# A change to a kernel

A Trainium2 kernel in raw Bass. Each change is traced through the code before it is run; then its result is given, and at the end why.

## The inputs

From the reference program:

~~~python
kernel_name = 'mk_adaln_d2_jaxref_r4_6d753e'
~~~

The reference program's inputs, by name, type and shape:

~~~text
L0_attn_X: float32 [2, 2048, 256]
L0_attn_W_q: float32 [256, 256]
L0_attn_W_k: float32 [256, 256]
L0_attn_W_v: float32 [256, 256]
L0_attn_W_o: float32 [256, 256]
L0_ffn_gate_w: float32 [8, 256]
L0_ffn_expert_w: float32 [8, 256, 256]
L0_c: float32 [2, 256]
L0_wmod: float32 [256, 1536]
L1_attn_key: float32 [512, 4, 256]
L1_attn_value: float32 [512, 4, 256]
L1_attn_u_w: float32 [512, 256]
L1_attn_u_b: float32 [512]
L1_attn_v_w: float32 [512, 256]
L1_attn_v_b: float32 [512]
L1_attn_o_w: float32 [256, 512]
L1_attn_o_b: float32 [256]
L1_attn_pos: float32 [8, 511]
L1_attn_zero: float32 [8, 1]
L1_attn_neg: float32 [8, 511]
L1_ffn_ln_w: float32 [256]
L1_ffn_Wg: float32 [256, 8]
L1_ffn_bg: float32 [8]
L1_ffn_W1a: float32 [8, 256, 1024]
L1_ffn_b1a: float32 [8, 1024]
L1_ffn_W1b: float32 [8, 256, 1024]
L1_ffn_b1b: float32 [8, 1024]
L1_ffn_W2: float32 [8, 1024, 256]
L1_ffn_b2: float32 [8, 256]
L1_c: float32 [2, 256]
L1_wmod: float32 [256, 1536]
~~~

## The kernel

This version passes the check below. Parts that the changes do not touch are left out, as marked.

~~~python
from contextlib import ExitStack
import numpy as np
import concourse.bass as bass
from concourse import mybir
F32 = mybir.dt.float32
BF16 = mybir.dt.bfloat16
I32 = mybir.dt.int32
U32 = mybir.dt.uint32
F32R = mybir.dt.float32r
ACT = mybir.ActivationFunctionType
ALU = mybir.AluOpType
AX = mybir.AxisListType
B, T, D = 2, 2048, 256
NTOK = B * T
P = 128
KT = D // P
CH = 512
TPC = CH // P
NCH = NTOK // CH
CPS = T // CH
NT = NTOK // P
H0, DH = 16, 16
HG = 4
NS = B * H0 // HG
JT = T // P
VW = 32
SPLIT = 3
Q_PARTS = (0, 0, 1, 1, 0, 2)
K_PARTS = (0, 1, 0, 1, 2, 0)
QROWS = DH * len(Q_PARTS)
EPS = 1e-5
MASKED = -1e30
# ... lines 33 to 37 left out
ST = 512
SPT = ST // P
# ... lines 40 to 46 left out
REGION = NTOK + ST
NSLOT = E1 * REGION + ST
ZW = SPT * D
# ... lines 50 to 53 left out
    def __init__(self, engine, sem, start=0):
        self.engine, self.sem, self.start, self.n = engine, sem, start, 0
    def add(self, instruction):
        instruction.then_inc(self.sem, 1)
        self.n += 1
# ... lines 59 to 63 left out
def first(i):
    return isinstance(i, int) and i == 0
def at(i, step, n):
    return slice(i * step, i * step + n) if isinstance(i, int) else bass.ds(i * step, n)
class Mem:
    of_stage, cleared = [], []
    def __init__(self, nc, stack):
        self.nc, self.stack = nc, stack
    def sb(self, name, shape, dt=F32):
        return self.stack.enter_context(self.nc.sbuf_tensor(name, shape, dt))
    def ps(self, name, shape, dt=F32):
        return self.stack.enter_context(self.nc.psum_tensor(name, shape, dt))
    def sem(self, name):
        taken = self.nc.alloc_semaphore(name)
        Mem.of_stage.append(taken)
        return taken
SA, CA, GA, SB_, CB, GB = range(6)
def modulation(nc, a, k):
    with ExitStack() as stack:
        m = Mem(nc, stack)
        wm = m.sb("wm", [P, 2, KT, 6 * D])
        cT = m.sb("cT", [P, 2, KT, B])
# ... lines 86 to 92 stand in the diff
        product, copied, own = m.sem("mod_product"), m.sem("mod_copied"), m.sem("mod_own")
        x_loaded = [m.sem(f"x_loaded{b}") for b in range(B)]
        LOADS = 6
        with nc.Block() as block:
            @block.gpsimd
            def _(pool):
                for b in range(B):
                    pool.dma_start(k.x[:, b * JT:(b + 1) * JT, :],
                                   a["x"][b * T:(b + 1) * T, :].rearrange("(t p) d -> p t d", p=P)).then_inc(x_loaded[b], 16)
            @block.sync
            def _(sp):
                sp.dma_start(cT[:, 0, :, :], a["cT0"]).then_inc(loaded, 16)
                sp.dma_start(cT[:, 1, :, :], a["cT1"]).then_inc(loaded, 16)
# ... lines 106 to 112 stand in the diff
                act.wait_ge(loaded, 16 * LOADS)
                nc.scalar.activation(silu_c[:, :, :, :], cT[:, :, :, :], ACT.Silu).then_inc(c_ready, 1)
                n = 0
                for layer in range(2):
                    for b in range(B):
                        for half in range(3):
                            act.wait_ge(product, n + 1)
                            nc.scalar.activation(
                                k.mods[layer][:, b, 2 * half:2 * half + 2, :],
                                pm[:, n % 2, :].rearrange("p (s d) -> p s d", s=2), ACT.Copy).then_inc(copied, 1)
# ... lines 123 to 140 left out
            def _(dve):
                nc.vector.memset(ones[:, :], 1.0).then_inc(ones_set, 1)
                dve.wait_ge(ones_set, 1)
# ... lines 144 to 149 left out
                for b in range(B):
                    dve.wait_ge(x_loaded[b], 16)
                    with dve.Fori(b * JT, (b + 1) * JT) as t:
                        nc.vector.bn_stats(out=k.stats[:, at(t, 1, 1), :].rearrange("p o s -> p (o s)"),
                                           in_=k.x[:, at(t, 1, 1), :].rearrange("p o d -> p (o d)"))
# ... lines 155 to 161 stand in the diff
                        own_n.add(nc.vector.tensor_scalar(mods[:, :, which, :], mods[:, :, which, :], 1.0, None, ALU.add))
def guard_gates(nc, k, own, sign, mag):
    for mods in k.mods:
        for which in (GA, GB):
            gate = mods[:, :, which, :]
# ... lines 167 to 205 left out
def projections(nc, a, k):
    with ExitStack() as stack:
# ... lines 208 to 222 left out
        h_ready, turned, hT_high, hT_ready = m.sem("a_h_ready"), m.sem("a_turned"), m.sem("a_hT_high"), m.sem("a_hT_ready")
# ... lines 224 to 228 left out
        own, ones_set = m.sem("a_own"), m.sem("a_ones_set")
# ... lines 230 to 241 left out
        with nc.Block() as block:
# ... lines 243 to 267 left out
                def add(i, qk):
                    pool.wait_ge(qk_taken, 4 * i + 2 * qk + 2)
                    if not first(i):
                        pool.wait_ge(last_part, 2 * i + qk - 1)
                    nc.gpsimd.tensor_tensor(rem[:, qk, :, :], rot[:, qk, 0, :, :], rot[:, qk, 1, :, :],
                                            ALU.add).then_inc(rot_ready, 1)
# ... lines 274 to 330 left out
            def _(act):
# ... lines 332 to 342 left out
                def split(i, qk):
                    act.wait_ge(rot_ready, 2 * i + qk + 1)
                    if not first(i):
                        act.wait_ge(parts_stored[qk], 16 * SPLIT * i)
                    nc.scalar.activation(parts[:, qk, 0, :, :], rem[:, qk, :, :], ACT.Copy).then_inc(rounded, 1)
                    act.wait_ge(rem_ready, 2 * i + qk + 1)
                    nc.scalar.activation(parts[:, qk, 1, :, :], rem[:, qk, :, :], ACT.Copy).then_inc(rounded, 1)
# ... lines 350 to 356 left out
                for cols in columns:
                    nc.scalar.activation(w[:, HI, :, cols], raw[:, :, cols], ACT.Copy).then_inc(w_high, 1)
# ... lines 359 to 361 left out
            def _(pe):
                def turn(i):
# ... lines 364 to 370 left out
                    last.then_inc(turned, 1)
# ... lines 372 to 403 left out
UNITS = sum(TPC * (c + 1) for c in range(CPS))
NBUF = 3
# ... lines 406 to 429 stand in the diff
        o_taken, o_turned, att_ready = m.sem("o_taken"), m.sem("o_turned"), m.sem("att_ready")
# ... lines 431 to 446 stand in the diff
        assert (NS - 2) % NBUF == 0
        def ends_chunk(u):
            c, i, bank, hp = max_units[u]
            return (i, bank, hp) == (TPC - 1, c, HG // 2 - 1)
        def all_stages(engine, stage):
            stage(0, 0, True, 1)
            with engine.Fori(0, (NS - 2) // NBUF) as turn:
# ... lines 454 to 468 stand in the diff
                    src = k.qk_scr[qk, part][at(s, HG * DH, HG * DH), columns].rearrange("(h d) t -> d h t", h=HG)
                    engine.dma_start(dst[DH * g:DH * (g + 1), s % NBUF, :, columns], src).then_inc(loaded, 16)
        def load_values(engine, s, loaded):
            engine.dma_start(va[:, s % NBUF, :, :], k.v_scr[s, :, :, :]).then_inc(loaded, 16)
# ... lines 473 to 492 stand in the diff
                    n = CPS * s + c
                    sp.wait_ge(max_rows_ready, n + 1)
                    sp.dma_start(k.max_scr[c % 2], max_rows[:, c % 2, :]).then_inc(max_stored, 16)
                    sp.wait_ge(max_stored, 16 * n + 16)
                    if not first(n):
                        sp.wait_ge(max_placed, 16 * n)
                    sp.dma_start(qa[QROWS:QROWS + SPLIT, buf, :, c * CH:(c + 1) * CH],
                                 k.max_scr[c % 2].rearrange("(o h) t -> o h t", o=SPLIT)).then_inc(max_placed, 16)
                def stage(s, buf, more, loads):
                    for n in range(UNITS):
                        turned = maxima_turned_at(s, n, more)
# ... lines 504 to 506 left out
                load_stage(sp, 0, slice(T // 2, T), stage0_rest_loaded)
                load_values(sp, 0, stage0_rest_loaded)
                for c in range(2):
                    place(0, 0, c)
                all_stages(sp, stage)
            @block.tensor
            def _(pe):
# ... lines 514 to 662 stand in the diff
            def _(dve):
                def take_max(s, u):
# ... lines 665 to 671 stand in the diff
                    step = Count(dve, own, MAX_OWN * n)
                    dve.wait_ge(max_taken, NMAX * s + sum(ends_chunk(u) * (u + 1) for u in range(NMAX) if max_units[u][0] == c))
                    if not first(n):
                        dve.wait_ge(max_turned, n)
                    part = [max_parts[:, :, q, :].rearrange("p i h -> p h i") for q in range(SPLIT)]
                    step.step(nc.vector.tensor_reduce(out=row_max[:, :, :], in_=tile_max[:, :, :, 0:c + 1],
                                                      op=ALU.max, axis=AX.X))
                    step.step(nc.vector.tensor_scalar(part[0], row_max[:, :, :], -1.0, None, ALU.mult))
                    step.step(nc.vector.scalar_tensor_tensor(out=max_rest[:, :, :], in0=row_max[:, :, :], scalar=-1.0,
                                                             in1=part[0], op0=ALU.mult, op1=ALU.subtract))
# ... lines 682 to 692 stand in the diff
                        k.x[:, at(b * JT + c * TPC, 1, TPC), at(s % (H0 // HG), HG * DH, HG * DH)]
                        .rearrange("p u (h d) -> p u h d", h=HG),
                        o[:, :, :, 0:DH], recip[:, :, :].unsqueeze(3).to_broadcast([P, TPC, HG, DH]),
# ... lines 696 to 712 stand in the diff
                    take_max(0, u)
# ... lines 714 to 720 stand in the diff
        w = m.sb("wo", [P, KT, D])
        xin = m.sb("o_xin", [P, 2, TPC, D])
# ... lines 723 to 726 left out
        p_o = m.ps("o_po", [P, TPC, D])
        w_loaded, still_ready = m.sem("o_w_loaded"), m.sem("o_still_ready")
        x_loaded = [m.sem(f"o_x_loaded{n}") for n in range(2)]
        turned, aT_ready, product = m.sem("o_turned_"), m.sem("o_aT_ready"), m.sem("o_product")
        scaled, x1_ready = m.sem("o_scaled"), m.sem("o_x1_ready")
        with nc.Block() as block:
            @block.sync
            def _(sp):
                def load(i, par):
                    sp.dma_start(xin[:, par, :, :],
                                 a["x"][at(i, CH, CH), :].rearrange("(u p) d -> p u d", p=P)).then_inc(x_loaded[par], 16)
# ... lines 738 to 745 left out
            def _(act):
                def chunk(i):
                    if not first(i):
                        act.wait_ge(turned, i)
                    nc.scalar.activation(still[:, :, :], k.x[:, at(i, TPC, TPC), :], ACT.Copy).then_inc(still_ready, 1)
                    act.wait_ge(turned, i + 1)
                    if not first(i):
                        act.wait_ge(product, i)
                    nc.scalar.activation(aT[:, :, :], p_t[:, :, :], ACT.Copy).then_inc(aT_ready, 1)
# ... lines 755 to 758 left out
            def _(pe):
                def chunk(i):
# ... lines 761 to 765 left out
                    last.then_inc(turned, 1)
# ... lines 767 to 792 left out
def top1_experts(nc, a, k):
# ... lines 794 to 796 left out
    with ExitStack() as stack:
# ... lines 798 to 811 left out
        loaded = m.sem("c_loaded")
        w_high, w_ready = m.sem("c_w_high"), m.sem("c_w_ready")
        h_centered, h_scaled, h_ready = m.sem("c_h_centered"), m.sem("c_h_scaled"), m.sem("c_h_ready")
        turned, hT_high, hT_ready, gate_psum = m.sem("c_turned"), m.sem("c_hT_high"), m.sem("c_hT_ready"), m.sem("c_gate_psum")
        picked, onehot_ready, expert_psum = m.sem("c_picked"), m.sem("c_onehot_ready"), m.sem("c_expert_psum")
# ... lines 817 to 822 stand in the diff
            tile(1, 1, 2)
            with engine.Fori(1, NT // 2 - 1) as i:
# ... lines 825 to 830 left out
        with nc.Block() as block:
            @block.sync
            def _(sp):
                sp.dma_start(raw_gate[:, :, :], a["gateT"].rearrange("(k p) n -> p k n", p=P)).then_inc(loaded, 16)
# ... lines 835 to 840 stand in the diff
                    pool.wait_ge(h_centered, t + 1)
# ... lines 842 to 870 left out
            def _(act):
                def round_hT(t, par):
                    act.wait_ge(turned, t + 1)
                    nc.scalar.activation(hT[:, par, HI, :, :], p_t[:, :, :], ACT.Copy).then_inc(hT_high, 1)
                def tile(t, par, more):
# ... lines 876 to 880 left out
                    for e in range(HALF, E0):
                        act.wait_ge(expert_psum, BANKS * t + e // EPB + 1)
                        nc.scalar.activation(terms[:, e - HALF, :], p_e[:, e // EPB, (e % EPB) * D:(e % EPB + 1) * D],
                                             ACT.Copy, scale=onehot[:, par, e:e + 1]).then_inc(taken_act, 1)
                act.wait_ge(loaded, 16 * LOADS)
                nc.scalar.activation(gate[:, HI, :, :], raw_gate[:, :, :], ACT.Copy).then_inc(w_high, 1)
                for bank in range(BANKS):
                    nc.scalar.activation(bank_of(w, HI, bank), raw[:, :, bank * CH:(bank + 1) * CH], ACT.Copy).then_inc(w_high, 1)
# ... lines 889 to 891 left out
            def _(pe):
                def turn(t, par):
# ... lines 894 to 898 left out
                    last.then_inc(turned, 1)
# ... lines 900 to 910 left out
                def experts(t, par, bank):
                    if first(t):
                        pe.wait_ge(w_ready, bank + 2)
                    elif bank < BANKS // 2:
                        pe.wait_ge(taken_dve, HALF * (t - 1) + EPB * (bank + 1))
                    else:
                        pe.wait_ge(taken_act, HALF * (t - 1) + EPB * (bank - BANKS // 2 + 1))
# ... lines 918 to 930 left out
            def _(dve):
# ... lines 932 to 960 left out
                def tile(t, par, more):
# ... lines 962 to 971 left out
                    if more:
                        rest_of_hT(t + 1, 1 - par)
                    if not first(t):
# ... lines 975 to 980 stand in the diff
                center(1, 1)
# ... lines 982 to 985 left out
def layer1(nc, a, k):
    with ExitStack() as stack:
# ... lines 988 to 994 left out
        iota, later, ones = m.sb("r_iota", [P, E1]), m.sb("r_later", [P, P]), m.sb("r_ones", [P, P])
# ... lines 996 to 1021 left out
        count, nhalf, both = m.sb("r_count", [P, E1]), m.sb("r_nhalf", [P, E1]), m.sb("r_both", [P, 2, E1])
        ends, start = m.sb("r_ends", [P, 2, 2, E1]), m.sb("r_start", [P, 2, E1])
        base, tail_f = m.sb("r_base", [P, 2, E1]), m.sb("r_tail_f", [P, E1])
# ... lines 1025 to 1028 left out
        zeros = u_sb[:, 0, 0, :]
# ... lines 1030 to 1032 left out
        p_o = m.ps("d_po", [P, TPC, D])
# ... lines 1034 to 1043 left out
        turned, copied = m.sem("l_turned"), m.sem("l_copied")
# ... lines 1045 to 1067 left out
        with nc.Block() as block:
# ... lines 1069 to 1092 left out
            def _(pool):
# ... lines 1094 to 1096 left out
                def bias_rows(j):
# ... lines 1098 to 1100 left out
                    rows = h[:, j // B % 2, j % B, :, :]
# ... lines 1102 to 1247 left out
            def _(pe):
# ... lines 1249 to 1280 left out
                def scores(j):
                    if j == 0:
                        pe.wait_ge(small_loaded, 16 * SMALL_LOADS)
                    pe.wait_ge(copied, turn_no[2, j] + 1)
                    if j >= B:
                        pe.wait_ge(ranked, j // B)
                    for u in range(TPC):
                        for kt in range(KT):
                            last = nc.tensor.matmul(p_l[:, j % 2, u, :], zT[:, j % 2, kt, u * P:(u + 1) * P],
                                                    w_l[:, kt, :], start=kt == 0, stop=kt == KT - 1)
                    last.then_inc(logit_psum, 1)
# ... lines 1292 to 1333 left out
            def _(dve):
# ... lines 1335 to 1370 left out
                def weigh(j):
# ... lines 1372 to 1374 left out
                    rows = xn_all[:, rows_of(j), :]
# ... lines 1376 to 1400 left out
                def residual(c, n):
                    j = B * c + n
                    hh, x = h[:, c % 2, n, :, :], k.x[:, rows_of(j), :]
# ... lines 1404 to 1413 left out
                def spread(j):
                    rows = rows_of(j)
# ... lines 1416 to 1576 left out
def routed_experts(nc, a, k):
    with ExitStack() as stack:
# ... lines 1579 to 1595 left out
        turned, xT_high, xT_ready = m.sem("f_turned"), m.sem("f_xT_high"), m.sem("f_xT_ready")
# ... lines 1597 to 1606 left out
        def piece(q, one, two):
            which, n = pieces[q]
# ... lines 1609 to 1617 left out
        with nc.Block() as block:
            @block.sync
            def _(sp):
                def load(t):
                    size, par = SIZES[t], t % 2
                    if t:
                        sp.wait_ge(turned, t)
                    row = sp.value_load(k.rows[0:1, t:t + 1], min_val=0, max_val=NSLOT - ST)
                    sp.dma_start(x[:, 0:size // P, :], k.x_slots[bass.ds(row, size), :].rearrange("(u p) d -> p u d", p=P)
                                 ).then_inc(x_loaded, 16)
                    if t >= 2:
                        sp.wait_ge(w1_ready, PIECES1 * (t - 1))
                        sp.wait_ge(w2_ready, PIECES2 * (t - 1))
                    e = sp.value_load(k.owners[0:1, t:t + 1], min_val=0, max_val=E1 - 1)
                    for ab, src in enumerate((a["W1a"], a["W1b"])):
                        sp.dma_start(raw1[:, par, ab * KT:(ab + 1) * KT, :],
                                     src[bass.ds(e, 1), :, :].rearrange("o (k p) f -> p (o k) f", p=P)
                                     ).then_inc(w1_loaded[par], 16)
                    sp.dma_start(raw2[:, par, :, :], a["W2"][bass.ds(e, 1), :, :].rearrange("o (k p) d -> p (o k) d", p=P)
                                 ).then_inc(w2_loaded[par], 16)
                    if t >= 2:
                        sp.wait_ge(y_ready, t - 1)
                    sp.dma_start(b1[:, par, :], a["b1"][bass.ds(e, 1), :, :].rearrange("o p f -> (o p) f")
                                 ).then_inc(b_loaded[par], 16)
                    sp.dma_start(b2[:, par, :], a["b2"][bass.ds(e, 1), :].rearrange("o d -> (o d)").partition_broadcast(P)
                                 ).then_inc(b_loaded[par], 16)
# ... lines 1644 to 1851 left out
                    sp.wait_ge(stored[par], 16 * (NCH // 2))
class Kept:
# ... lines 1854 to 1860 stand in the diff
        self.spread, self.neghalf = m.sb("spread", [P, NT]), m.sb("neghalf", [P, NT])
# ... lines 1862 to 1867 left out
        self.owners, self.rows = m.sb("owners", [P, NTILES], I32), m.sb("rows", [P, NTILES], I32)
# ... lines 1869 to 1873 left out
        self.x_slots, self.y_slots = dram("x_slots", [NSLOT, D]), dram("y_slots", [NSLOT, D])
# ... lines 1875 to 1882 left out
    for sem in Mem.of_stage:
        nc.sync.sem_clear(sem)
    for sem in Mem.cleared:
# ... lines 1886 to 1910 left out
def lay_out(inputs):
# ... lines 1912 to 1940 left out
    table = np.concatenate([lin, np.multiply(lin, HT), experts * REGION, experts, experts])
    a["tile_table"] = np.tile(table.astype(np.float32), (P, 1))
    theta = np.power(np.float32(10000.0), np.float32(-2.0) * np.arange(DH // 2, dtype=np.float32) / np.float32(DH))
    angle = (np.arange(T, dtype=np.float32)[:, None] * theta[None, :]).T.repeat(2, axis=0)
# ... lines 1945 to 1952 stand in the diff
    from concourse.bass_utils import run_bass_kernel_spmd
# ... lines 1954 to 1961 left out
~~~

## The check

Each version is built for the chip and then run in the instruction-level simulator with its race detector on. The run must end, and the outputs must be finite and agree with the reference within bounds. A version can fail by a data race, a semaphore race, a deadlock, NaN or inf, wrong values, a read of memory that it has not written, or a refusal by the build. The simulator fills memory that was never written with NaN and refuses most reads of bytes that still belong to an earlier tile.

## Change 1, to the kernel above

~~~diff
--- before.py
+++ after.py
@@ -86,7 +86,7 @@
         silu_c = m.sb("silu_c", [P, 2, KT, B])
         ones = m.sb("mod_ones", [P, P])
         cb = m.sb("cb", [P, 2, KT, B, P])
-        masks = m.sb("masks_f32", [P, 2, P])
+        masks = m.sb("masks_f32", [P, P])
         pm = m.ps("pmod", [P, 2, 2 * D])
         loaded = k.constants_loaded
         c_ready, cb_ready, ones_set = m.sem("silu_c_ready"), m.sem("cb_ready"), m.sem("mod_ones_set")
@@ -106,7 +106,7 @@
                 for layer, name in enumerate(("wmod0", "wmod1")):
                     sp.dma_start(wm[:, layer, :, :], a[name].rearrange("(k p) n -> p k n", p=P)).then_inc(loaded, 16)
                 sp.dma_start(k.ident[:, :], a["ident"]).then_inc(loaded, 16)
-                sp.dma_start(masks[:, :, :], a["masks"]).then_inc(loaded, 16)
+                sp.dma_start(masks[:, :], a["masks"]).then_inc(loaded, 16)
                 sp.wait_ge(loaded, 16 * LOADS)
             @block.scalar
             def _(act):
@@ -155,7 +155,7 @@
                 dve.wait_ge(loaded, 16 * LOADS)
                 own_n = Count(dve, own)
                 own_n.add(nc.vector.tensor_copy(k.identb[:, :], k.ident[:, :]))
-                own_n.add(nc.vector.tensor_copy(k.masks[:, :, :], masks[:, :, :]))
+                own_n.add(nc.vector.tensor_copy(k.masks[:, :], masks[:, :]))
                 dve.wait_ge(copied, 6 * B)
                 for mods in k.mods:
                     for which in (CA, CB):
@@ -406,24 +406,25 @@
 def attention(nc, a, k):
     with ExitStack() as stack:
         m = Mem(nc, stack)
+        NPROBS, NSCORES = 3, 3
         qa = m.sb("qa", [P, NBUF, HG, T], BF16)
         ka = m.sb("ka", [P, NBUF, HG, T], BF16)
         va = m.sb("va3", [P, NBUF, JT, HG * VW])
-        probs = m.sb("probs", [P, 2, HG, CH])
+        probs = m.sb("probs", [P, NPROBS, HG, CH])
         tile_max = m.sb("tile_max", [P, HG, TPC, CPS])
         row_max = m.sb("row_max", [P, HG, TPC])
         max_rest = m.sb("max_rest", [P, HG, TPC])
         max_parts = m.sb("max_parts", [P, TPC, SPLIT, HG], BF16)
         max_rows = m.sb("max_rows", [SPLIT * HG, 2, CH], BF16)
-        o_sb = m.sb("o_sb", [P, 2, CH])
+        o_sb = m.sb("o_sb", [P, CH])
         recip = m.sb("recip", [P, TPC, HG])
-        p_s = m.ps("p_s", [P, 2, CH])
+        p_s = m.ps("p_s", [P, NSCORES, CH])
         p_m = m.ps("p_m", [P, 2, 2, CH])
         p_o = m.ps("p_o", [P, CH])
-        p_misc = m.ps("p_misc", [P, CH])
         stage_loaded, stage0_loaded = [m.sem(f"stage_loaded{n}") for n in range(NBUF)], m.sem("stage0_loaded")
         stage0_rest_loaded = m.sem("stage0_rest_loaded")
         scores_ready, probs_ready, probs_used = m.sem("scores_ready"), m.sem("probs_ready"), m.sem("probs_used")
+        diag_masked = m.sem("diag_masked")
         max_scores, max_taken = m.sem("max_scores"), m.sem("max_taken")
         max_parts_ready, max_turned, max_rows_ready = m.sem("max_parts_ready"), m.sem("max_turned"), m.sem("max_rows_ready")
         max_stored, max_placed = m.sem("max_stored"), m.sem("max_placed")
@@ -431,16 +432,24 @@
         ones_set, own, recip_ready = m.sem("ones_set"), m.sem("b_own"), m.sem("recip_ready")
         sign, mag = (probs[:, 0, n, :].rearrange("p (b d) -> p b d", b=B) for n in range(2))
         gates_own = m.sem("b_gates_own")
-        zeros, zeros_set, slots_zeroed = m.sb("zeros", [P, ZW]), m.sem("zeros_set"), m.sem("slots_zeroed")
         LOADS = 2 * len(Q_PARTS) + 1
         NMAX = 2 * UNITS
         MAX_OWN = 4
-        ZEROS = -(-(NSLOT // ST) // (NS - 1))
         units = [(c, j) for c in range(CPS) for j in range(TPC * (c + 1))]
         max_units = [(c, i, bank, hp) for c in range(CPS) for i in range(TPC) for bank in range(c + 1)
                      for hp in range(HG // 2)]
         assert len(max_units) == NMAX == 2 * len(units)
+        diag_no = {}
+        for n, (c, j) in enumerate(units):
+            if j >= TPC * c:
+                diag_no[n] = len(diag_no)
+        DIAGS = len(diag_no)
         MAX_LEAD = 22
+        MAXIMA = [(2, 1), (1, 0), (1, 0), (1, 0), (2, 1), (1, 2), (2, 1), (1, 0), (2, 0), (2, 0),
+                  (2, 0), (1, 1), (1, 0), (2, 0), (2, 1), (1, 0), (2, 1), (1, 1), (1, 1), (2, 0),
+                  (2, 1), (1, 0), (1, 0), (1, 1), (2, 1), (1, 1), (1, 1), (1, 0), (1, 0), (2, 1),
+                  (1, 0), (2, 1), (1, 2), (2, 1), (1, 0), (2, 1), (1, 1), (1, 1), (1, 1), (1, 0)]
+        assert sum(map(sum, MAXIMA)) == NMAX
         TURN_MAXIMA = {5: (2, False), 19: (3, False), 23: (0, True), 31: (1, True)}
         AFTER_O, AFTER_TURN_O = 0, 3
         assert UNITS - MAX_LEAD == 18 and AFTER_TURN_O == TPC - 1
@@ -454,15 +463,66 @@
                 for n in range(1, NBUF + 1):
                     stage(NBUF * turn + n, n % NBUF, True, turn + (n + 1) // NBUF + ((n + 1) % NBUF > 0))
             stage(NS - 1, (NS - 1) % NBUF, False, 0)
-        def max_unit(s, n, more):
-            if n + MAX_LEAD < UNITS:
-                return s, n + MAX_LEAD
-            return (s + 1, n + MAX_LEAD - UNITS) if more else None
+        def maxima_of(n, pair, more):
+            u0 = 2 * MAX_LEAD + sum(map(sum, MAXIMA[:n])) + (MAXIMA[n][0] if pair else 0)
+            return [u for u in range(u0, u0 + MAXIMA[n][pair]) if u < NMAX or more]
         def maxima_turned_at(s, n, more):
             c, following = TURN_MAXIMA.get(n, (None, False))
             if c is None or following and not more:
                 return None
             return (s + 1 if following else s), c
+        def output_at(s, n):
+            c, j = units[n]
+            if j != AFTER_TURN_O or not c and first(s):
+                return None
+            return (s, c - 1) if c else (s - 1, CPS - 1)
+        M_ORDER, S_ORDER = [], []
+        for n, (c, j) in enumerate(units):
+            M_ORDER += [("max", u) for pair in range(2) for u in maxima_of(n, pair, True)]
+            S_ORDER += [("exp", HG * n + h) for h in range(HG)]
+            if n in TURN_MAXIMA:
+                S_ORDER.append(("rows", CPS * TURN_MAXIMA[n][1] + TURN_MAXIMA[n][0]))
+            if j == AFTER_TURN_O:
+                M_ORDER.append(("out", c - 1))
+        M_AT, S_AT = {x: i for i, x in enumerate(M_ORDER)}, {x: i for i, x in enumerate(S_ORDER)}
+        assert len(M_ORDER) % 2 == 0
+        def m_bank(x):
+            return M_AT[x] % 2
+        def s_bank(x, buf):
+            return (M_SHIFT * buf + S_AT[x]) % NSCORES
+        M_SHIFT = len(S_ORDER) % NSCORES
+        def wait_m_bank(pe, s, x, more):
+            i = M_AT[x] - 2
+            if i < 0:
+                what, which = M_ORDER[i]
+                which -= NMAX if what == "max" else CPS
+                if first(s):
+                    what, which = "max", 2 * MAX_LEAD + i
+            else:
+                what, which = M_ORDER[i]
+            if first(s) and (what, which) == ("out", -1):
+                what, which = M_ORDER[i - 2]
+            if not more and what == "max" and which >= NMAX:
+                while what == "max" and which >= NMAX:
+                    i -= 2
+                    what, which = M_ORDER[i]
+            if what == "max":
+                pe.wait_ge(max_taken, NMAX * s + which + 1)
+            else:
+                pe.wait_ge(att_ready, CPS * s + which + 2)
+        def wait_s_bank(pe, s, x, more):
+            i = S_AT[x] - NSCORES
+            if i < 0 and first(s):
+                if i + NSCORES < 2:
+                    pe.wait_ge(max_rows_ready, i + NSCORES + 1)
+                return
+            if not more and S_ORDER[i][0] == "rows" and S_ORDER[i][1] >= CPS:
+                i -= NSCORES
+            what, which = S_ORDER[i]
+            if what == "rows":
+                pe.wait_ge(max_rows_ready, CPS * (s if i >= 0 else s - 1) + which + 1)
+            else:
+                pe.wait_ge(probs_ready, HG * UNITS * s + which + 1 - (0 if i >= 0 else HG * UNITS))
         def load_stage(engine, s, columns, loaded):
             for g, (qp, kp) in enumerate(zip(Q_PARTS, K_PARTS)):
                 for dst, qk, part in ((qa, 0, qp), (ka, 1, kp)):
@@ -473,20 +533,29 @@
         with nc.Block() as block:
             @block.gpsimd
             def _(pool):
-                nc.gpsimd.memset(ka[QROWS:QROWS + SPLIT, :, :, :], 1.0).then_inc(ones_set, 1)
-                for s in range(1, NS):
-                    if s == 1:
-                        pool.wait_ge(stage0_rest_loaded, 16 * LOADS)
+                def load(s):
                     if s >= NBUF:
                         pool.wait_ge(probs_used, UNITS * (s - NBUF + 1))
                     load_stage(pool, s, slice(0, T), stage_loaded[s % NBUF])
                     load_values(pool, s, stage_loaded[s % NBUF])
-                    if s == 1:
-                        pool.wait_ge(zeros_set, 1)
-                    for t in range((s - 1) * ZEROS, min(s * ZEROS, NSLOT // ST)):
-                        pool.dma_start(k.y_slots[t * ST:(t + 1) * ST, :].rearrange("(p u) d -> p (u d)", p=P), zeros[:, :]
-                                       ).then_inc(slots_zeroed, 16)
-                pool.wait_ge(slots_zeroed, 16 * (NSLOT // ST))
+                def mask(s, n):
+                    c, j = units[n]
+                    lo = (j - TPC * c) * P
+                    for h in range(HG):
+                        pool.wait_ge(probs_ready, HG * (UNITS * s + n) + h + 1)
+                        block_ = probs[:, (UNITS * s + n) % NPROBS, h, lo:lo + P]
+                        last = nc.gpsimd.affine_select(block_, block_, pattern=[[1, P]], compare_op=ALU.is_ge, fill=0.0, base=0,
+                                                       channel_multiplier=-1)
+                    last.then_inc(diag_masked, 1)
+                nc.gpsimd.memset(ka[QROWS:QROWS + SPLIT, :, :, :], 1.0).then_inc(ones_set, 1)
+                pool.wait_ge(stage0_rest_loaded, 16 * LOADS)
+                for s in range(1, NBUF):
+                    load(s)
+                for s in range(NS):
+                    for n in diag_no:
+                        mask(s, n)
+                    if s + NBUF < NS:
+                        load(s + NBUF)
             @block.sync
             def _(sp):
                 def place(s, buf, c):
@@ -514,149 +583,131 @@
                 def maximum(s, buf, u):
                     c, i, bank, hp = max_units[u]
                     width = CH if bank < c else P * (i + 1)
-                    if u >= 2 or not first(s):
-                        pe.wait_ge(max_taken, NMAX * s + u - 1)
+                    at_bank = m_bank(("max", u if u >= 2 * MAX_LEAD else u + NMAX))
                     for hh in range(2):
                         hd = 2 * hp + hh
                         q0 = (c * TPC + i) * P
-                        last = nc.tensor.matmul(p_m[:, u % 2, hh, 0:width], qa[0:QROWS, buf, hd, q0:q0 + P],
+                        last = nc.tensor.matmul(p_m[:, at_bank, hh, 0:width], qa[0:QROWS, buf, hd, q0:q0 + P],
                                                 ka[0:QROWS, buf, hd, bank * CH:bank * CH + width],
                                                 start=True, stop=bank < c)
                         if bank == c:
-                            last = nc.tensor.matmul(p_m[:, u % 2, hh, width - P:width], k.identb[:, :],
-                                                    k.masks[:, 0, :], start=False, stop=True)
+                            last = nc.tensor.matmul(p_m[:, at_bank, hh, width - P:width], k.identb[:, :],
+                                                    k.masks[:, :], start=False, stop=True)
                     last.then_inc(max_scores, 1)
-                def scores(s, buf, n, h):
+                def scores(s, buf, n, h, more):
                     c, j = units[n]
                     lo = max(0, j - TPC * c) * P
-                    if HG * n + h >= 2 or not first(s):
-                        pe.wait_ge(probs_ready, HG * (UNITS * s + n) + h - 1)
-                    last = nc.tensor.matmul(p_s[:, h % 2, lo:CH], ka[0:QROWS + SPLIT, buf, h, j * P:(j + 1) * P],
-                                            qa[0:QROWS + SPLIT, buf, h, c * CH + lo:(c + 1) * CH],
-                                            start=True, stop=j < TPC * c)
-                    if j >= TPC * c:
-                        last = nc.tensor.matmul(p_s[:, h % 2, lo:lo + P], k.identb[:, :], k.masks[:, 1, :],
-                                                start=False, stop=True)
-                    last.then_inc(scores_ready, 1)
+                    x = ("exp", HG * n + h)
+                    wait_s_bank(pe, s, x, more)
+                    nc.tensor.matmul(p_s[:, s_bank(x, buf), lo:CH], ka[0:QROWS + SPLIT, buf, h, j * P:(j + 1) * P],
+                                     qa[0:QROWS + SPLIT, buf, h, c * CH + lo:(c + 1) * CH],
+                                     start=True, stop=True).then_inc(scores_ready, 1)
                 def values(s, buf, n):
                     c, j = units[n]
                     lo = max(0, j - TPC * c) * P
-                    pe.wait_ge(probs_ready, HG * (UNITS * s + n) + HG)
+                    if n in diag_no:
+                        pe.wait_ge(diag_masked, DIAGS * s + diag_no[n] + 1)
+                    else:
+                        pe.wait_ge(probs_ready, HG * (UNITS * s + n) + HG)
                     if j == 0 and (c or not first(s)):
                         pe.wait_ge(o_taken, CPS * s + c)
                     for h in range(HG):
                         last = nc.tensor.matmul(p_o[VW * h:VW * (h + 1), lo:CH], va[:, buf, j, VW * h:VW * (h + 1)],
-                                                probs[:, n % 2, h, lo:CH], start=j == 0, stop=j == TPC * (c + 1) - 1)
+                                                probs[:, (buf * UNITS + n) % NPROBS, h, lo:CH], start=j == 0, stop=j == TPC * (c + 1) - 1)
                     last.then_inc(probs_used, 1)
-                def turn_maxima(n):
+                def turn_maxima(n, at_bank):
                     pe.wait_ge(max_parts_ready, n + 1)
-                    rows = p_misc[:, :].bitcast(BF16)
+                    rows = p_s[:, at_bank, :].bitcast(BF16)
                     for i in range(TPC):
                         last = nc.tensor.transpose(rows[0:SPLIT * HG, i * P:(i + 1) * P],
                                                    max_parts[:, i, :, :].rearrange("p s h -> p (s h)"), k.identb[:, :])
                     last.then_inc(max_turned, 1)
-                def turn_outputs(n, parity):
-                    pe.wait_ge(o_taken, n + 1)
+                def turn_outputs(s, c, at_bank):
+                    pe.wait_ge(o_taken, CPS * s + c + 1)
                     for u in range(TPC):
-                        last = nc.tensor.transpose(p_misc[:, u * P:(u + 1) * P], o_sb[:, parity, u * P:(u + 1) * P],
+                        last = nc.tensor.transpose(p_m[:, at_bank, 0, u * P:(u + 1) * P], o_sb[:, u * P:(u + 1) * P],
                                                    k.ident[:, :])
                     last.then_inc(o_turned, 1)
-                def turn_m(s, c):
-                    if c == 2 and not first(s):
-                        pe.wait_ge(att_ready, CPS * s + 1)
-                    elif c == 0:
-                        pe.wait_ge(max_rows_ready, CPS * s)
-                    elif c == 2:
-                        pe.wait_ge(max_rows_ready, 2)
-                    elif c == 3:
-                        pe.wait_ge(att_ready, CPS * s + 3)
-                    else:
-                        pe.wait_ge(att_ready, CPS * s)
-                    turn_maxima(CPS * s + c)
-                def turn_o(s, c, more):
-                    if c == 1:
-                        pe.wait_ge(att_ready, CPS * s + 2)
-                    elif c == 0:
-                        pe.wait_ge(max_rows_ready, CPS * s + 3)
-                    elif c == 2:
-                        pe.wait_ge(max_rows_ready, CPS * s + (5 if more else 4))
-                    else:
-                        pe.wait_ge(max_rows_ready, CPS * s + (6 if more else 4))
-                        if not more:
-                            pe.wait_ge(att_ready, CPS * s + 4)
-                    turn_outputs(CPS * s + c, c % 2)
                 def stage(s, buf, more, loads):
                     nbuf = (buf + 1) % NBUF
                     for n, (c, j) in enumerate(units):
                         if j == 0:
                             pe.wait_ge(max_placed, 16 * (CPS * s + c + 1))
-                        for h in range(HG):
-                            scores(s, buf, n, h)
-                            if h == 1:
+                        for pair in range(2):
+                            scores(s, buf, n, 2 * pair, more)
+                            scores(s, buf, n, 2 * pair + 1, more)
+                            if pair:
                                 if n:
                                     values(s, buf, n - 1)
                                 elif not first(s):
                                     values(s - 1, (buf - 1) % NBUF, UNITS - 1)
-                        w = max_unit(s, n, more)
-                        if w:
-                            own_stage = n + MAX_LEAD < UNITS
-                            if w[1] == 0:
-                                pe.wait_ge(stage_loaded[nbuf], 16 * LOADS * loads)
-                            for u in (2 * w[1], 2 * w[1] + 1):
-                                maximum(w[0], buf if own_stage else nbuf, u)
+                            for u in maxima_of(n, pair, more):
+                                if u == NMAX:
+                                    pe.wait_ge(stage_loaded[nbuf], 16 * LOADS * loads)
+                                wait_m_bank(pe, s, ("max", u), more)
+                                if u < NMAX:
+                                    maximum(s, buf, u)
+                                else:
+                                    maximum(s + 1, nbuf, u - NMAX)
                         turned = maxima_turned_at(s, n, more)
                         if turned:
-                            turn_m(*turned)
-                        if j == AFTER_TURN_O and c:
-                            turn_o(s, c - 1, more)
-                        elif j == AFTER_TURN_O and not first(s):
-                            turn_o(s - 1, CPS - 1, True)
+                            x = ("rows", CPS * TURN_MAXIMA[n][1] + TURN_MAXIMA[n][0])
+                            wait_s_bank(pe, s, x, more)
+                            turn_maxima(CPS * turned[0] + turned[1], s_bank(x, buf))
+                        out = output_at(s, n)
+                        if out:
+                            x = ("out", c - 1)
+                            wait_m_bank(pe, s, x, more)
+                            turn_outputs(*out, m_bank(x))
                 pe.wait_ge(stage0_loaded, 16 * (LOADS - 1))
                 for u in range(2 * MAX_LEAD):
                     if max_units[u][:3] == (CPS // 2, 0, 0) and u % 2 == 0:
                         pe.wait_ge(stage0_rest_loaded, 16 * LOADS)
+                    if u >= 2:
+                        pe.wait_ge(max_taken, u - 1)
                     maximum(0, 0, u)
                     if ends_chunk(u):
-                        c = max_units[u][0]
-                        if c:
-                            pe.wait_ge(max_rows_ready, c)
-                        turn_maxima(c)
+                        turn_maxima(max_units[u][0], max_units[u][0])
                 pe.wait_ge(ones_set, 1)
                 all_stages(pe, stage)
                 values(NS - 1, (NS - 1) % NBUF, UNITS - 1)
-                turn_o(NS - 1, CPS - 1, False)
+                pe.wait_ge(att_ready, CPS * NS - 1)
+                pe.wait_ge(max_taken, NMAX * NS)
+                turn_outputs(NS - 1, CPS - 1, 0)
             @block.scalar
             def _(act):
-                def exponentials(s, n):
+                def exponentials(s, buf, n):
                     c, j = units[n]
                     lo = max(0, j - TPC * c) * P
-                    if n >= 2 or not first(s):
-                        act.wait_ge(probs_used, UNITS * s + n - 1)
+                    if n >= NPROBS or not first(s):
+                        act.wait_ge(probs_used, UNITS * s + n - NPROBS + 1)
                     for h in range(HG):
                         act.wait_ge(scores_ready, HG * (UNITS * s + n) + h + 1)
-                        nc.scalar.activation(probs[:, n % 2, h, lo:CH], p_s[:, h % 2, lo:CH], ACT.Exp,
+                        nc.scalar.activation(probs[:, (buf * UNITS + n) % NPROBS, h, lo:CH],
+                                             p_s[:, s_bank(("exp", HG * n + h), buf), lo:CH], ACT.Exp,
                                              scale=DH ** -0.5).then_inc(probs_ready, 1)
                 def take_o(s, c, n_last):
                     act.wait_ge(probs_used, UNITS * s + n_last + 1)
-                    nc.scalar.activation(o_sb[:, c % 2, :], p_o[:, :], ACT.Copy).then_inc(o_taken, 1)
-                def take_rows(n, c):
+                    nc.scalar.activation(o_sb[:, :], p_o[:, :], ACT.Copy).then_inc(o_taken, 1)
+                def take_rows(n, c, at_bank):
                     act.wait_ge(max_turned, n + 1)
                     if not (isinstance(n, int) and n < 2):
                         act.wait_ge(max_stored, 16 * (n - 1))
-                    nc.scalar.activation(max_rows[:, c % 2, :], p_misc[:, :].bitcast(BF16)[0:SPLIT * HG, 0:CH],
+                    nc.scalar.activation(max_rows[:, c % 2, :], p_s[:, at_bank, :].bitcast(BF16)[0:SPLIT * HG, 0:CH],
                                          ACT.Copy).then_inc(max_rows_ready, 1)
                 def stage(s, buf, more, loads):
                     for n, (c, j) in enumerate(units):
-                        exponentials(s, n)
+                        exponentials(s, buf, n)
                         if j == AFTER_O and c:
                             take_o(s, c - 1, n - 1)
                         elif j == AFTER_O and not first(s):
                             take_o(s - 1, CPS - 1, UNITS - 1)
-                        turned = maxima_turned_at(s, n - 1, more)
+                        turned = maxima_turned_at(s, n, more)
                         if turned:
-                            take_rows(CPS * turned[0] + turned[1], turned[1])
+                            at_bank = s_bank(("rows", CPS * TURN_MAXIMA[n][1] + TURN_MAXIMA[n][0]), buf)
+                            take_rows(CPS * turned[0] + turned[1], turned[1], at_bank)
                 for c in range(2):
-                    take_rows(c, c)
+                    take_rows(c, c, c)
                 all_stages(act, stage)
                 take_o(NS - 1, CPS - 1, UNITS - 1)
             @block.vector
@@ -665,7 +716,8 @@
                     c, i, bank, hp = max_units[u]
                     width = CH if bank < c else P * (i + 1)
                     dve.wait_ge(max_scores, NMAX * s + u + 1)
-                    nc.vector.tensor_reduce(out=tile_max[:, 2 * hp:2 * hp + 2, i, bank], in_=p_m[:, u % 2, :, 0:width],
+                    at_bank = m_bank(("max", u if u >= 2 * MAX_LEAD else u + NMAX))
+                    nc.vector.tensor_reduce(out=tile_max[:, 2 * hp:2 * hp + 2, i, bank], in_=p_m[:, at_bank, :, 0:width],
                                             op=ALU.max, axis=AX.X).then_inc(max_taken, 1)
                 def split_max(s, c):
                     n = CPS * s + c
@@ -682,11 +734,11 @@
                     step.step(nc.vector.tensor_copy(part[1], max_rest[:, :, :]))
                     nc.vector.tensor_tensor(part[2], max_rest[:, :, :], part[1], ALU.subtract).then_inc(max_parts_ready, 1)
                     assert step.n == MAX_OWN
-                def divide(s, c):
+                def divide(s, c, at_bank):
                     n = CPS * s + c
                     b = s // (H0 // HG)
                     dve.wait_ge(o_turned, n + 1)
-                    o = p_misc[:, :].rearrange("p (u h w) -> p u h w", u=TPC, h=HG)
+                    o = p_m[:, at_bank, 0, :].rearrange("p (u h w) -> p u h w", u=TPC, h=HG)
                     nc.vector.reciprocal(recip[:, :, :], o[:, :, :, DH]).then_inc(recip_ready, 1)
                     dve.wait_ge(recip_ready, n + 1)
                     nc.vector.tensor_tensor(
@@ -696,17 +748,15 @@
                         ALU.mult).then_inc(att_ready, 1)
                 def stage(s, buf, more, loads):
                     for n, (c, j) in enumerate(units):
-                        w = max_unit(s, n, more)
-                        if w:
-                            for u in (2 * w[1], 2 * w[1] + 1):
-                                take_max(w[0], u)
-                                if ends_chunk(u):
-                                    split_max(w[0], max_units[u][0])
-                        if j == AFTER_TURN_O and c:
-                            divide(s, c - 1)
-                        elif j == AFTER_TURN_O and not first(s):
-                            divide(s - 1, CPS - 1)
-                nc.vector.memset(zeros[:, :], 0.0).then_inc(zeros_set, 1)
+                        for pair in range(2):
+                            for u in maxima_of(n, pair, more):
+                                of, v = (s, u) if u < NMAX else (s + 1, u - NMAX)
+                                take_max(of, v)
+                                if ends_chunk(v):
+                                    split_max(of, max_units[v][0])
+                        out = output_at(s, n)
+                        if out:
+                            divide(*out, m_bank(("out", c - 1)))
                 nc.vector.memset(recip[:, :, :], 0.0).then_inc(att_ready, 1)
                 guard_gates(nc, k, Count(dve, gates_own), sign, mag)
                 for u in range(2 * MAX_LEAD):
@@ -714,7 +764,7 @@
                     if ends_chunk(u):
                         split_max(0, max_units[u][0])
                 all_stages(dve, stage)
-                divide(NS - 1, CPS - 1)
+                divide(NS - 1, CPS - 1, 0)
 def output_projection(nc, a, k):
     with ExitStack() as stack:
         m = Mem(nc, stack)
@@ -817,6 +867,7 @@
         taken_dve, taken_act = m.sem("c_taken_dve"), m.sem("c_taken_act")
         paired, half_ready, summed = m.sem("c_paired"), m.sem("c_half_ready"), m.sem("c_summed")
         own = m.sem("c_own")
+        zeros, zeros_set, slots_zeroed = m.sb("zeros", [P, ZW]), m.sem("zeros_set"), m.sem("slots_zeroed")
         LOADS, PICKS = 3, 3
         def all_tiles(engine, tile):
             tile(0, 0, 2)
@@ -835,6 +886,11 @@
                 sp.dma_start(iota[:, :], a["iota8"]).then_inc(loaded, 16)
                 sp.dma_start(raw[:, :, :], a["expertT"].rearrange("(k p) n -> p k n", p=P)).then_inc(loaded, 16)
                 sp.wait_ge(loaded, 16 * LOADS)
+                sp.wait_ge(zeros_set, 1)
+                with sp.Fori(0, NSLOT // ST) as t:
+                    sp.dma_start(k.y_slots[at(t, ST, ST), :].rearrange("(p u) d -> p (u d)", p=P), zeros[:, :]
+                                 ).then_inc(slots_zeroed, 16)
+                sp.wait_ge(slots_zeroed, 16 * (NSLOT // ST))
             @block.gpsimd
             def _(pool):
                 def scale(t, par):
@@ -975,6 +1031,7 @@
                         finish(t - 1, 1 - par)
                     if more:
                         pick(t + 1, 1 - par)
+                nc.vector.memset(zeros[:, :], 0.0).then_inc(zeros_set, 1)
                 aggregate(nc, Count(dve, own), k).then_inc(k.ve_ready, 1)
                 dve.wait_ge(k.rstd_ready, 2)
                 center(0, 0)
@@ -1854,7 +1911,7 @@
     def __init__(self, nc, m):
         self.ident = m.sb("ident", [P, P])
         self.identb = m.sb("identb", [P, P], BF16)
-        self.masks = m.sb("masks", [P, 2, P], BF16)
+        self.masks = m.sb("masks", [P, P], BF16)
         self.mods = [None, m.sb("mods1", [P, B, 6, D])]
         self.stats = m.sb("stats", [P, NT, 6])
         self.mean, self.ve, self.rstd = m.sb("mean", [P, NT]), m.sb("ve", [P, NT]), m.sb("rstd", [P, NT])
@@ -1945,8 +2002,7 @@
     sign = np.where(np.arange(DH) % 2 == 0, -1, 1).astype(np.float32)[:, None]
     a["trig"] = np.stack([np.tile(np.cos(angle), (P // DH, 1)), np.tile(sign * np.sin(angle), (P // DH, 1))], axis=1)
     a["ident"] = np.eye(P, dtype=np.float32)
-    later = np.triu(np.full((P, P), MASKED, np.float32), 1)
-    a["masks"] = np.stack([later, later.T], axis=1)
+    a["masks"] = np.triu(np.full((P, P), MASKED, np.float32), 1)
     return {n: np.ascontiguousarray(v) for n, v in a.items()}
 def kernel(**inputs):
     import concourse.bacc as bacc
~~~

### Trace

1. The diff, in order.
 - Modulation: `masks` loses an axis, as do its DMA, the copy to `k.masks`, `Kept.masks` and `a["masks"]`.
 - Attention tiles: `probs` 2 to 3 slots, `p_s` 2 to 3 banks, `p_misc` removed, `o_sb` 2 to 1 slot, `diag_masked` added, `zeros` moved.
 - Schedule: `MAXIMA`, `M_ORDER`, `S_ORDER`, bank functions and two wait functions.
 - Pool: `load`, `mask` with `affine_select`, fully unrolled.
 - PE: `maximum`, `scores`, `values`, turns and the prologue. ACT: `exponentials`, `take_o`, `take_rows`. DVE: `take_max`, `divide`.
 - top1_experts: `zeros` memset on DVE, and a `Fori` of y_slots DMAs on SP.

2. Masks. `np.triu(..., 1)` is [128,128]; SBUF tile, bf16 tile and the matmul operand `k.masks[:, :]` all are [P, P]. Index 0 was `later`, the matrix kept. LOADS stays 6: two cT, two wmod, ident, masks. This closes.

3. PSUM. `p_s` 3 banks, `p_m` 2*2=4 banks, `p_o` 1: 8 banks of 2 KiB. It was 2+4+1+1=8. SBUF: probs grows 8 KiB, `o_sb` falls 2 KiB, and zeros (ZW=4*256 floats) gives 4 KiB back; masks fall 256 B in the kept area. Net growth in attention is about 2 KiB. Attention's named tiles: qa 3*4*2048*2=48 KiB, ka 48, va 3*16*128*4=24, probs 24, and small ones, near 150 KiB; k.x adds 32*256*4=32 KiB, mods1 12 KiB, near 195 KiB without the omitted tiles. The total cannot be formed from the printed lines. The zeros in top1_experts add 4 KiB there, with that stage's tiles omitted too.

4. Counts. UNITS = 4+8+12+16=40, NMAX=80, MAX_LEAD=22, so the prologue does u=0..43. MAXIMA has 40 rows. Row sums: first ten 3,1,1,1,3,3,3,1,2,2 =20; second 2,2,1,2,3,1,3,2,2,2=20; third 3,1,1,2,3,2,2,1,1,3=19; fourth 1,3,3,3,1,3,2,2,2,1=21. The total is 80. u runs from 44 to 123; own stage 44..79 is 36. First 18 rows sum to 20+16=36, so u=80 begins at row 18, pair 0.

5. Is `M_ORDER` of even length? 80 maxima plus 4 outs (j==3 for each c), 84, so parity carries over a stage boundary. `S_ORDER`: 160 exps plus 4 rows=164, 164%3=2=`M_SHIFT`. The offset of stage s should be 2*s mod 3; with buf=s%3, 2*buf mod 3 equals it. This closes. `probs` slot: (buf*40+n)%3 equals (40s+n)%3, since buf differs from s by a multiple of 3.

6. Row positions. TURN_MAXIMA at n=5 (c=2), 19 (c=3), 23 (following 0), 31 (following 1). Chunk ends in units: chunk c has 4*(c+1)*2 maxima, ends at u=7, 23, 47, 79. Prologue to 43 turns c=0 and 1 only. Chunk 2 ends at u=47: rows 0 to 1 give 44,45,46 and 47, issued by n=1, before n=5. Chunk 3 ends at 79: done by n=17, before 19. Following 0 ends at u=87: rows 18.. from 80: n=18 two (81), n=19 two (83), n=20 three (86), n=21 one (87); before 23. Following 1 ends at 103: n=22: 88, n=23: 90, n=24: 93, n=25: 95, n=26: 97, n=27: 98, n=28: 99, n=29: 102, n=30: 103. Before 31. This closes.

7. Does split_max on DVE wait in a cycle with the turn? `max_turned >= n` for split n demands turn n-1 earlier on PE. Split 2 at n=1 needs turn 1, in the prologue. Split 3 at n=17 needs turn 2 at n=5. Split 4 at n=21 needs turn at 19. Split 5 at n=30 needs turn at 23. Next stage split 6 at n=1 needs turn 5 at n=31. No cycle here.

8. Placement: `max_placed >= 16*(4s+c+1)` at j==0. c=2 starts at n=12, needing turn at 5; c=3 starts at n=24, needing turn at 19. SP `maxima_turned_at` follows. For the following stage's chunks 0 and 1, the place overwrites qa rows of `nbuf`; the next buffer's rows QROWS.. are read by stage s-2's scores. SP's wait for that is transitive through max_rows_ready, take_rows after ACT's exps. ACT now takes rows at n rather than n+1, still after exps of stage s. Closes.

9. `wait_m_bank`. In steady state x waits for the drain of item i-2, which used the same bank. For `max`, `max_taken >= 80s+which+1`, which in 44..123: counts continue across stages, so this is exact. For i<0, which -= 80 (123 becomes 43) or out -= 4. Last items of M_ORDER: n=39 gives (1,0), so u=123; n=38 (1,1): 121, 122. Thus M_ORDER[-1]=123, [-2]=122. For x at i=0, M_ORDER[-2]=122, minus 80 is 42; first gives 44-2=42. Good, equal. For out c at stage s: order ("out", c-1), att_ready >= 4s+which+2; divide(s,c-1) is increment number 4s+(c-1)+1 plus the memset's one: 4s+which+2. Right; which=-1 gives 4s+1, the previous chunk 3's divide: n=4s-1, number 4s+1. Right. ACT's or guard's recip memset counts one as before.
 - first(s) with ("out",-1): replaced by M_ORDER[i-2], a max used two before in the same bank. Out -1 sits after n=3 (3+1+1+1 = index 6), so i-2=4, max. Closes.
 - Bank of prologue: `m_bank(u+80)`, u=0..43 mapped to 80..123. Does alternation hold in the prologue, where outs lie between? PE waits `max_taken >= u-1`, meaning u-2 drained. The outs after n=19.. within 80..123: out for j=3 occurs at n=3, 7, 15, 27. The out at n=27 lies between u=98 and 99. So prologue u=18 (98) and u=19 (99) have M indices differing by 2: the same bank. PE at u=19 waits `max_taken >= 18`, which covers u=0..17, not u=18. So would u=19 write the bank while DVE still reads u=18?

10. Test that exactly. Maxima through n=27: 80 at n=18; counts for n=18..27 are 2,2,3,1,1,2,3,2,2,1=19, so u=98 is last of n=27. Units at c: c=0 n 0-3, c=1 n 4-11, c=2 n 12-23, c=3 n 24-39; j=3 falls at n=3, 7, 15, 27. Out at n=27 does follow u=98 and precede u=99. M indices: before 98 there are 54 maxima (44..97) and three outs: 57; out at 58; 99 at 59. Banks 57%2=1 and 59%2=1. So prologue u=18 and u=19 share `p_m` bank pair 1.
 - PE's u=19: `pe.wait_ge(max_taken, u - 1)` = 18. `max_taken` reaches 18 when u=17 is reduced. u=18's reduction, `take_max(0, 18)`, starts after max_scores 19. `maximum(0,0,19)` has no other wait: u=18 is chunk 1 (u 8..23), `ends_chunk` fires at 7 and 23 only; stage0_rest at chunk 2. So PE runs u=19 straight after u=18.

11. Could the queue order close it? Both maxima are on PE; the DVE read of u=18 waits on `max_scores >= 19` and PE writes u=19 with nothing after that read. The Trainium skill states that a TensorE write and a VectorE read of one bank and quadrant at once raise a PSUM collision, with no arbitration. Does the bank region overlap? u=18: chunk 1 units go i in 0..3, bank 0..1, hp 0..1; offset 10: i=2, bank 1, hp 0, hh 0 and 1 with width 384. u=19: same i and bank, hp=1. Both write `p_m[:, 1, hh, 0:384]`, the same bytes.

12. Does the expression for `at_bank` alter this? `m_bank(("max", u if u >= 44 else u + 80))` gives keys 98 and 99, both in M_AT. DVE uses the same formula, so both agree on the bank; nothing else orders them. The steady stage has no such gap, since `wait_m_bank` follows M_ORDER.

13. Remaining places. `wait_s_bank` for first(s), i+3<2 covers indices 0 and 1 against prologue rows in banks 0 and 1: closes. Pool `mask` waits per head for probs_ready, and `values` waits diag_masked, so ACT's later reuse through probs_used is ordered; SBUF only, legal for Pool. `o_sb` with one slot: take_o after exps n of the next chunk; previous transposes at j==3 precede values PE issues before probs_used for that chunk, closed in PE order. zeros DMA waits zeros_set and ends on a full count.

14. Weighing. Every schedule contains the missing wait at prologue u=19: DVE's reduction of u=18 and PE's write of u=19 touch the same bank, ordered by nothing. The detector should report this unordered PSUM pair early in attention, before the finite results could be judged; space is the only earlier risk and its growth is small. Forecast: a data race.

Verdict before the run: it fails with a data race (chance of passing: 6 in 100).

### Result

The version failed with a data race.

~~~text
PsumBankConflict: PSUM bank conflict (core 0): PE WRITE(p_m) and the earlier DVE READ(p_m) both use PSUM bank 5, partitions 0-31, and nothing orders them: the earlier instruction is DVE instruction #200 and engine PE is only synchronized with DVE instructions through #199.
Prior Instruction I-12871 : DVE TensorReduce wait:S[max_scores]>=19 out=[dt.float32@tile_max_set+9:[[64, 128], [16, 2]]] in=[dt.float32@p_m_set+1024:[[2048, 128], [512, 2], [1, 384]]] op=AluOpType.max axis=AxisListType.X  update:S[max_taken]++1
Current Instruction I-2946 :  PE Matmult wait:S[max_taken]>=18 out=[dt.float32@p_m_set+1024:[[2048, 128], [1, 384]]] in=[dt.bfloat16@ka_set+4608:[[24576, 96], [1, 384]], dt.bfloat16@qa_set+4864:[[24576, 96], [1, 128]]] start_tensor_calc=True stop_tensor_calc=False tile_size=(128, 128) tile_position=(0, 0) 
~~~

## Trying a fix

Step 10: DVE's `max_scores` 19 read is u=18; PE's `max_taken` 18 covers only u=17. Keep `m_bank`, wait one more when adjacent banks match. Same slip: the last `turn_outputs` reuses bank pair 0 after `divide(NS-1, 2)`, increment `CPS * NS`, but waits for `CPS * NS - 1`.

~~~diff
--- before.py
+++ after.py
@@ -665,5 +665,6 @@
                         pe.wait_ge(stage0_rest_loaded, 16 * LOADS)
                     if u >= 2:
-                        pe.wait_ge(max_taken, u - 1)
+                        repeated = m_bank(("max", u + NMAX)) == m_bank(("max", u - 1 + NMAX))
+                        pe.wait_ge(max_taken, u if repeated else u - 1)
                     maximum(0, 0, u)
                     if ends_chunk(u):
@@ -672,5 +673,5 @@
                 all_stages(pe, stage)
                 values(NS - 1, (NS - 1) % NBUF, UNITS - 1)
-                pe.wait_ge(att_ready, CPS * NS - 1)
+                pe.wait_ge(att_ready, CPS * NS)
                 pe.wait_ge(max_taken, NMAX * NS)
                 turn_outputs(NS - 1, CPS - 1, 0)
~~~

At u=19 PE waits for 19 reductions, which include u=18; elsewhere in the prologue the old count suffices. DVE takes u=18 without needing u=19, so no cycle forms. The final wait is met by `divide(NS-1, 2)`, whose transposes PE issued at n=27. No tile or increment count changes. The remaining risk is a fault hidden further on, in the bank functions, the Pool masks or the left-out lines. Chance of passing: 85 in 100.

The patched version passed the check.

The pass confirms that both waits together leave no unordered bank reuse in the simulator; it was not run on a chip. The patch cures the fault and keeps the change whole. It gives up one overlap: PE issues u=19 only after DVE's reduction of u=18. Using banks `u % 2` in the prologue on both engines is another place to mend. "covers only u=17" is false: 18 covers u=0 to u=17. The `att_ready` hunk was not tested alone.

## Why change 1 failed

The deciding rule is on the Trainium skill's PSUM page: two engines on one bank and quadrant must be ordered. Before the change the index `u % 2` alternated strictly, so a wait for `u - 1` reductions always covered the bank's previous user.

The epilogue falls under the same rule, though no run showed it as a message. Before the change the transposed outputs went to `p_misc`, and `turn_o` waited there for `CPS * s + 4`, which is `CPS * NS` for the last stage.

That page says hardware does not arbitrate and colliding reads return wrong data, so on a chip the maxima could come out wrong; that was not run.

The trace in hindsight. The forecast of a data race was right, and steps 9 to 11 decided it. One remark in step 9 is false: the `recip` memset that adds one to `att_ready` is DVE's own `nc.vector.memset(recip[:, :, :], 0.0)`, not ACT's or the guard's; the count of one is right. The result settles the question that closes step 9.

The trace missed the second fault, in the epilogue, which no step examined. The out at index 58 uses bank pair 0 as the last `turn_outputs` does. All maxima of the last stage are issued by n=17, before that out's divide, so the wait `pe.wait_ge(max_taken, NMAX * NS)` does not order it. The patched version waits for `CPS * NS`; the epilogue fault itself was never run alone. Step 3 could not finish its space sum, since tiles are left out; the pass shows that the space suffices.

To carry over. When buffer slots change from plain alternation to an index from a shared schedule list, check every wait that still counts back a fixed number of items, in the prologue and the epilogue, against the real previous user of that bank.
